# A change to a kernel

A Trainium2 kernel in Tile for eight cores. Each change is traced through the code before it is run; then its result is given, and at the end why.

## The inputs

From the reference program:

~~~python
kernel_name = 'mk_recurrent_d1_jaxref_r4_b1900b'
~~~

The reference program's inputs, by name, type and shape, before any split over the cores:

~~~text
L0_attn_x: bfloat16 [8, 1024, 256]
L0_attn_Wq: bfloat16 [256, 256]
L0_attn_Wk: bfloat16 [256, 256]
L0_attn_Wv: bfloat16 [256, 256]
L0_attn_Wo: bfloat16 [256, 256]
L0_attn_Wa: bfloat16 [256, 16]
L0_attn_ba: bfloat16 [16]
L0_attn_Wb: bfloat16 [256, 16]
L0_attn_bb: bfloat16 [16]
L0_attn_Wgd: bfloat16 [256, 128]
L0_attn_Wgu: bfloat16 [128, 256]
L0_attn_rms_w: bfloat16 [16, 16]
L0_attn_qcw: bfloat16 [256, 4]
L0_attn_qcb: bfloat16 [256]
L0_attn_kcw: bfloat16 [256, 4]
L0_attn_kcb: bfloat16 [256]
L0_attn_vcw: bfloat16 [256, 4]
L0_attn_vcb: bfloat16 [256]
L0_ffn_gate_w: bfloat16 [256, 8]
L0_ffn_w1: bfloat16 [8, 256, 512]
L0_ffn_b1: bfloat16 [8, 512]
L0_ffn_ln1_g: bfloat16 [8, 512]
L0_ffn_ln1_b: bfloat16 [8, 512]
L0_ffn_w2: bfloat16 [8, 512, 256]
L0_ffn_b2: bfloat16 [8, 256]
L0_ffn_ln_g: bfloat16 [256]
L0_ffn_ln_b: bfloat16 [256]
~~~

## The kernel

This version passes the check below. Parts that the changes do not touch are left out, as marked.

~~~python
import numpy as np
import concourse.bass as bass
import concourse.tile as tile
from concourse import mybir
from concourse.mybir import ActivationFunctionType as AF, AluOpType as ALU
F32 = mybir.dt.float32
BF = mybir.dt.bfloat16
U16 = mybir.dt.uint16
I32 = mybir.dt.int32
U32 = mybir.dt.uint32
AX = mybir.AxisListType
def input_shard_spec():
    return {"L0_attn_x": (("core_a", "core_b", "hbm"), None, None)}
def _consts():
    import ml_dtypes
    p = np.arange(128)
    c, t = p // 32, p % 32
    same = c[:, None] == c[None, :]
    tri_incl = (same & (t[:, None] <= t[None, :])).astype(np.float32)
    tri_excl = (same & (t[:, None] < t[None, :])).astype(np.float32)
    ind = (c[:, None] == np.arange(4)[None, :]).astype(np.float32)
    rep = lambda v: np.broadcast_to(np.asarray(v, np.float32)[None, :], (128, len(v)))
# ... lines 23 to 29 stand in the diff
    p64 = p % 64
    eye64 = (p64[:, None] == q[None, :]).astype(np.float32)
    eye32 = (t[:, None] == np.arange(32)[None, :]).astype(np.float32)
    samec = p64[:, None] // 32 == q[None, :] // 32
    strict = (samec & (p64[:, None] < q[None, :])).astype(np.float32)
    incl = (samec & (p64[:, None] <= q[None, :])).astype(np.float32)
    bfc = np.concatenate([ident, tri128, eye64, eye32, strict, strict, incl, incl], axis=1).astype(ml_dtypes.bfloat16)
# ... lines 37 to 42 left out
def kernel(tc, ins, outs):
# ... lines 44 to 54 left out
    P = {k[3:]: v[tuple(slice(None) for _ in v.shape)] for k, v in ins.items()}
    es = ExitStack()
    with es:
        sb = es.enter_context(tc.sbuf_pool(name="sb", bufs=1))
        eps_ = ExitStack()
# ... lines 60 to 68 stand in the diff
            return ps.tile([128, 1024], BF, name=name, tag="bank")
        def ibank(name="ibank"):
# ... lines 71 to 80 stand in the diff
            xh = wk.tile([128, n], F32, name=f"rsx{n}{tag}")
            u = wk.tile([128, n], F32, name=f"rsu{n}{tag}")
            e.tensor_scalar(y[:].bitcast(I32), x.bitcast(I32), -0.5, float(0x5F3759DF), op0=ALU.mult, op1=ALU.add)
            e.tensor_scalar(xh[:], x, -0.5, None, op0=ALU.mult)
            for it in range(iters):
                e.tensor_tensor(u[:], y[:], y[:], op=ALU.mult)
                e.tensor_tensor(u[:], u[:], xh[:], op=ALU.mult)
                e.scalar_tensor_tensor(out if it == iters - 1 else y[:], u[:], 1.5, y[:], op0=ALU.add, op1=ALU.mult)
# ... lines 89 to 95 left out
        for n, c in enumerate(("qcw", "kcw", "vcw")):
# ... lines 97 to 101 left out
        nc.sync.dma_start(out=Wab[:, :, 0:16], in_=P["attn_Wa"].rearrange("(k p) f -> p k f", p=128))
# ... lines 103 to 109 stand in the diff
        nc.sync.dma_start(out=brow[:, 784:800], in_=P["attn_bb"].unsqueeze(0))
        for n, c in enumerate(("qcb", "kcb", "vcb")):
            nc.sync.dma_start(out=brow[:, n * 256:(n + 1) * 256], in_=P["attn_" + c].unsqueeze(0))
# ... lines 113 to 138 left out
        ident, tri128, eye64, eye32 = bfc[:, 0:128], bfc[:, 128:256], bfc[:, 256:320], bfc[:, 320:352]
# ... lines 140 to 144 left out
        xnT = ea.tile([128, 2, 1027], BF, name="xnT")
# ... lines 146 to 151 stand in the diff
        vr = sb.tile([128, 8], F32, name="vr")
        xn = sb.tile([128, 8, 256], BF, name="xn")
        xT = ea.tile([128, 2, 1024], BF, name="xT")
        for hh in range(2):
# ... lines 156 to 162 left out
            for i in range(4 * hh, 4 * hh + 4):
                nc.vector.tensor_scalar(xn[:, i], xt[:, i], mv[:, i, 0:1], rstd[:, i:i + 1], op0=ALU.subtract, op1=ALU.mult)
        for hh in range(2):
            b = bankbf()
            for k in range(2):
                for i in range(4):
# ... lines 169 to 175 stand in the diff
            nc.scalar.copy(out=xT[:, :, hh * 512:hh * 512 + 512], in_=b[:].rearrange("p (k n) -> p k n", k=2))
# ... lines 177 to 188 left out
        be = sb.tile([128, 8, 16], F32, name="be")
        nc.vector.tensor_scalar(al[:], sab[:, :, 0:16], 0.1, 1.0, op0=ALU.max, op1=ALU.min)
        nc.vector.tensor_scalar(be[:], sab[:, :, 16:32], 1.0, None, op0=ALU.min)
        la = sb.tile([128, 8, 16], F32, name="la")
        nc.scalar.activation(la[:], al[:], AF.Ln)
        bg = bank("bg")
        laf = la[:].rearrange("p i h -> p (i h)")
# ... lines 196 to 200 left out
        nc.scalar.activation(ein[:].rearrange("p a b -> p (a b)"), bg[:, 0:256], AF.Exp)
# ... lines 202 to 214 stand in the diff
        nc.vector.tensor_tensor(beg[:], be[:], eng[:].rearrange("p (i h) -> p i h", h=16), op=ALU.mult)
        Wf = ea.tile([128, 4, 2, 768], BF, name="Wf")
        for t in range(4):
            cwb = wk.tile([128, 768], BF, name="cwb")
            for hh in range(2):
                b = ibank()
                for n in range(3):
                    nc.tensor.matmul(b[:, n * 128:(n + 1) * 128], cw[:, 3 * hh + n, t:t + 1].broadcast_to([128, 128]), ident, start=True, stop=True)
# ... lines 223 to 229 stand in the diff
        for k in range(2):
            nc.tensor.matmul(blg[:, 64:72], ones[:], gw[:, k], start=k == 0, stop=k == 1)
        sg = sb.tile([128, 8], F32, name="sg")
        nc.vector.tensor_copy(sg[:], blg[:, 64:72])
        lg = sb.tile([128, 8, 8], F32, name="lg")
        nc.vector.tensor_tensor(lg[:], mv[:, :, 0:1].broadcast_to([128, 8, 8]), sg[:].unsqueeze(1).broadcast_to([128, 8, 8]), op=ALU.mult)
        nc.vector.tensor_tensor(lg[:], blg[:, 0:64].rearrange("p (i e) -> p i e", e=8), lg[:], op=ALU.subtract)
# ... lines 237 to 246 left out
        for s_ in range(2):
            nc.vector.tensor_tensor(mask[s_][:], ixf[:, :, s_:s_ + 1].broadcast_to([128, 8, 8]), iota8.unsqueeze(1).broadcast_to([128, 8, 8]), op=ALU.is_equal)
# ... lines 249 to 251 left out
        bpos = hbank("bpos")
# ... lines 253 to 259 stand in the diff
        nc.vector.tensor_tensor(gt[:], bcnt[:, 0:8].unsqueeze(2).broadcast_to([128, 8, 8]), f32c[:, 268:276].unsqueeze(1).broadcast_to([128, 8, 8]), op=ALU.is_gt)
        nt_ = sb.tile([128, 8], F32, name="nt_")
        nc.vector.tensor_reduce(nt_[:], gt[:], axis=AX.X, op=ALU.add)
        en = sb.tile([128, 3, 8], F32, name="en")
        prev = nt_[:]
        for q, sh in enumerate((1, 2, 4)):
# ... lines 266 to 271 left out
        slot = sb.tile([128, 8, 8], F32, name="slot")
# ... lines 273 to 286 left out
        ohj = sb.tile([128, 24], BF, name="ohj")
        nc.vector.tensor_scalar(ohj[:, 0:23], ejf[:, 0:23], f32c[:, 335:336], None, op0=ALU.is_equal)
        for i in range(8):
            for s_ in range(2):
                sc = nc.gpsimd.indirect_dma_start(out=xd, out_offset=bass.IndirectOffsetOnAxis(ap=slot_i[:, s_, i:i + 1].bitcast(U32), axis=0), in_=xn[:, i], in_offset=None)
# ... lines 292 to 300 stand in the diff
        for f in range(4):
            nc.tensor.transpose(bt[:, f * 16:(f + 1) * 16], lgb[:, f * 128:(f + 1) * 128], ident[0:16, 0:16])
        lgT = sb.tile([128, 2, 8, 4], F32, name="lgT")
        nc.vector.tensor_copy(lgT[:].rearrange("p g e f -> p (g e) f"), bt[:, 0:64].rearrange("p (f n) -> p n f", f=4))
# ... lines 305 to 307 left out
        qk, VK, UW = [None] * 8, [None] * 8, [None] * 8
        sgd = sb.tile([128, 1024], BF, name="sgd")
        LP = [None] * 8
        X = [None] * 8
        def proj(q):
            for i in (2 * q, 2 * q + 1):
                b1 = bank()
                b2 = bank()
                qk[i] = wk.tile([128, 512], BF, name="qk", bufs=8)
                VK[i] = wk.tile([128, 2, 256], BF, name="VK", bufs=8)
                for (b, lo, n) in ((b1, 0, 512), (b2, 512, 256)):
                    nc.tensor.matmul(b[:, 0:n], ones[0:1, :], brow[0:1, lo:lo + n], start=True, stop=False)
                    for t in range(4):
                        for k in range(2):
# ... lines 322 to 329 stand in the diff
                b = bank()
# ... lines 331 to 333 left out
        def front(q):
            g2 = slice(2 * q, 2 * q + 2)
            ssf, rnf = ss[:, g2].rearrange("p i h -> p (i h)"), rn[:, g2].rearrange("p i h -> p (i h)")
            nc.vector.tensor_scalar(ssf, ssf, 1e-12, None, op0=ALU.max)
            rsqrt(rnf, ssf, 64)
            sQ = wk.tile([128, 2, 16], F32, name="sQ")
            sK1 = wk.tile([128, 2, 16], F32, name="sK1")
            sK2 = wk.tile([128, 2, 16], F32, name="sK2")
            nc.vector.tensor_tensor(sQ[:], rn[:, g2, 0:16], eiv[:, 0, g2], op=ALU.mult)
            nc.vector.scalar_tensor_tensor(sK1[:], rn[:, g2, 16:32], -1.0, eiv[:, 1, g2], op0=ALU.mult, op1=ALU.mult)
            nc.vector.tensor_tensor(sK2[:], rn[:, g2, 16:32], beg[:, g2], op=ALU.mult)
# ... lines 345 to 351 stand in the diff
                for hf in range(2):
                    nc.tensor.transpose(b[:, (hf * 2) * 128:(hf * 2 + 1) * 128], VK[i][:, 1, hf * 128:(hf + 1) * 128], ident)
                    nc.tensor.transpose(b[:, (hf * 2 + 1) * 128:(hf * 2 + 2) * 128], qk[i][:, hf * 128:(hf + 1) * 128], ident)
                    nc.tensor.transpose(b[:, (4 + hf) * 128:(5 + hf) * 128], qk[i][:, 256 + hf * 128:384 + hf * 128], ident)
                TQ = wk.tile([128, 4, 2, 128], BF, name="TQ")
                TK = wk.tile([128, 2, 128], BF, name="TK")
                nc.vector.tensor_copy(TK[:].rearrange("p a n -> p (a n)"), b[:, 512:768])
# ... lines 359 to 366 stand in the diff
                        hf, a, rr = n // 4, (n // 2) % 2, n % 2
                        a = a ^ rr
                        r = r2 * 2 + rr
# ... lines 370 to 375 stand in the diff
                    xo = XT[i][:, rh * 8:rh * 8 + 8].rearrange("p (a h) c -> p a h c", h=2)[:, :, :, 1::2]
                    lo = LP[i][:, 2 * rh:2 * rh + 2].rearrange("p r f (k h c) -> p (r f) k h c", k=2, h=2)[:, :, 0, :, 1::2]
                    nc.vector.copy_predicated(xo, mk[:, 0, 1::2].unsqueeze(1).unsqueeze(1).broadcast_to([128, 4, 2, 32]), lo)
        def hd(e):
            r, hf, hp = e // 4, (e // 2) % 2, e % 2
            return r, hf, hp, hf * 8 + r * 2 + hp
        A2 = (slice(0, 64), slice(64, 128))
        NM = [None] * 16
        MT = [None] * 16
# ... lines 385 to 395 stand in the diff
            def pt(i, e):
                r, hf, hp, h = hd(e)
                return LP[i][:, r, hf, 128 + hp * 64:192 + hp * 64]
            def prod(rh, lh, rhs):
                b = ibank()
                for e8 in range(8):
# ... lines 402 to 407 stand in the diff
                return ap.rearrange("p j (b s m) -> p j b s m", s=2, m=m)[:, :, :, s, :]
            def first(lv, i, rh):
                m = 2 << lv
                mm = half(mk[:, lv + 1].unsqueeze(1).broadcast_to([128, 8, 64]), 0, m)
                R = RI[lv][cnt[lv] % 3]
                cnt[lv] += 1
                b = prod(rh, lambda e: nl(i, e), lambda e: X[i][:, e])
                nc.vector.copy_predicated(half(R[:], 0, m), mm, half(b, 0, m))
                return R
            def second(lv, i, rh, R):
                m = 2 << lv
                es8 = slice(rh * 8, rh * 8 + 8)
                b3 = prod(rh, lambda e: R[:, e - rh * 8], lambda e: XT[i][:, e])
                if m < 8:
                    b2 = prod(rh, lambda e: XT[i][:, e], lambda e: R[:, e - rh * 8])
                    nc.scalar.copy(out=half(X[i][:, es8], 0, m), in_=half(b2, 0, m))
                nc.scalar.copy(out=half(XT[i][:, es8], 1, m), in_=half(b3, 1, m))
# ... lines 425 to 437 stand in the diff
                    h = hd(e)[3]
# ... lines 439 to 444 left out
            for i in vk:
# ... lines 446 to 458 stand in the diff
                for tl in range(2):
                    i = 2 * q + tl
                    for hf in range(2):
                        for r in range(4):
                            h0 = hf * 8 + r * 2
                            co = (tl * 2 + hf) * 64
                            nc.tensor.matmul(b[32 * r:32 * r + 32, co:co + 64], qk[i][pc, 256 + h0 * 16:288 + h0 * 16], UW[i][pc, h0:h0 + 2].rearrange("p h k d -> p k h d"), start=True, stop=True)
                nm = NM[q * 4 + c] = wk.tile([128, 2, 4, 32], BF, name="NM", bufs=8)
                gb = G[:, 4 * q:4 * q + 4, c].unsqueeze(2).broadcast_to([128, 4, 32])
                Gm = wk.tile([128, 4, 32], F32, name="Gm")
                GI = wk.tile([128, 4, 32], F32, name="GI")
                nc.gpsimd.tensor_tensor(Gm[:], gb, pairm.unsqueeze(1).broadcast_to([128, 4, 32]), op=ALU.mult)
                nc.gpsimd.tensor_tensor(GI[:], gb, eye32.unsqueeze(1).broadcast_to([128, 4, 32]), op=ALU.mult)
                gv = Gm[:].unsqueeze(2).broadcast_to([128, 4, 2, 32])
                nc.vector.tensor_tensor(nm[:].rearrange("p k a n -> p a k n"), b[:, 0:256].rearrange("p (a k n) -> p a k n", k=2, n=32), gv, op=ALU.mult)
                tm = wk.tile([128, 128], BF, name="tm", bufs=4)
# ... lines 475 to 480 stand in the diff
                qe = wk.tile([128, 256], BF, name="qe")
                nc.vector.tensor_tensor(qe[:].rearrange("p (h d) -> p h d", d=16), bv[:, :, 1], qk[i][:, 0:256].rearrange("p (h d) -> p h d", d=16), op=ALU.add)
                nc.scalar.copy(out=PU[i][:], in_=bv[:, :, 0])
                bt = bankbf()
# ... lines 485 to 490 stand in the diff
            for k in range(8 * q, min(8 * q + 8, 31)):
                i, c = k // 4, k % 4
                tl = i % 2
                b = bank()
                mt, nm = MT[q * 4 + c], NM[q * 4 + c]
                for hf in range(2):
                    for r in range(4):
# ... lines 498 to 503 stand in the diff
            for r in range(4):
                b = bank()
                pr = slice(32 * r, 32 * r + 32)
                for tl in range(2):
                    i = q * 2 + tl
                    for hf in range(2):
                        for c in range(4):
                            nc.tensor.matmul(b[32 * c:32 * c + 32, (tl * 2 + hf) * 32:(tl * 2 + hf) * 32 + 32], QE[i][pr, hf, 32 * c:32 * c + 32], S[i * 4 + c][pr, hf, :], start=True, stop=True)
# ... lines 512 to 517 stand in the diff
            so = wk.tile([128, 32], F32, name="so")
            nc.vector.tensor_reduce(so[:], sq[:].rearrange("p (h d) -> p h d", d=16), axis=AX.X, op=ALU.add)
            nc.vector.tensor_scalar(so[:], so[:], 1.0 / 16, 1e-6, op0=ALU.mult, op1=ALU.add)
            rsqrt(so[:], so[:], 32)
            og = wk.tile([128, 512], BF, name="og", bufs=1)
# ... lines 523 to 528 stand in the diff
                    nc.tensor.transpose(bt[:, (tl * 2 + k) * 128:(tl * 2 + k + 1) * 128], og2[:, tl * 256 + k * 128:tl * 256 + (k + 1) * 128], ident)
            oT = wk.tile([128, 512], BF, name="oT", bufs=1)
            nc.scalar.copy(out=oT[:], in_=bt[:, 0:512])
            by = bank()
            for tl in range(2):
                i = 2 * q + tl
                for k in range(2):
                    nc.tensor.matmul(by[:, tl * 256:(tl + 1) * 256], oT[:, (tl * 2 + k) * 128:(tl * 2 + k + 1) * 128], Wo2[:, k], start=k == 0, stop=k == 1)
                tmp = wk.tile([128, 256], BF, name="tmp", bufs=1)
# ... lines 538 to 549 stand in the diff
        eps_.close()
        lt = es.enter_context(tc.sbuf_pool(name="lt", bufs=1, reuse_waits="tile"))
# ... lines 552 to 556 left out
        for q in range(4):
# ... lines 558 to 561 left out
            nc.scalar.activation(tg[q][:].rearrange("p a f -> p (a f)"), b[:], AF.Tanh, scale=0.5)
        gf = []
        ejr = {}
        def ffn_h(j):
            if j % 2 == 0:
# ... lines 567 to 573 stand in the diff
                        if j == a == k == 0:
# ... lines 575 to 581 stand in the diff
            ea_ = nc.scalar.value_load(ej[0:1, j:j + 1], min_val=0, max_val=7)
            b = hbank()
            nc.tensor.matmul(b[:], ohj[:, j:j + 1].broadcast_to([128, 128]), b12[:, 0:512], start=True, stop=False)
            for k in range(2):
                nc.tensor.matmul(b[:], xgT[:, xo + k * 128:xo + (k + 1) * 128], w1f[:, bass.ds(e * 1024 + k * 512, 512)], start=False, stop=k == 1)
# ... lines 587 to 610 stand in the diff
            nc.scalar.copy(out=yg[:, j % 2], in_=by[:, 0:256])
            if j % 2 == 1 or j == 22:
                nt = j % 2 + 1
# ... lines 614 to 624 stand in the diff
            c1 = sb.tile([128, 8], F32, name="c1")
            c2 = sb.tile([128, 8], F32, name="c2")
            nc.scalar.activation(c1[:], dl[:], AF.Tanh, scale=0.5)
            nc.vector.tensor_scalar(c2[:], c1[:], -0.5, 0.5, op0=ALU.mult, op1=ALU.add)
            nc.vector.tensor_scalar(c1[:], c1[:], 0.5, 0.5, op0=ALU.mult, op1=ALU.add)
            y12 = lt.tile([128, 2, 8, 256], BF, name="y12")
            for i in range(8):
                for s_ in range(2):
                    nc.gpsimd.indirect_dma_start(out=y12[:, s_, i], out_offset=None, in_=yd, in_offset=bass.IndirectOffsetOnAxis(ap=slot_i[:, s_, i:i + 1].bitcast(U32), axis=0))
            gf[:] = [lt.tile([128, 256], BF, name=f"gf{i}") for i in range(8)]
# ... lines 635 to 641 stand in the diff
                nc.vector.bn_stats(hs[:], acc[:, i])
                nc.vector.bn_aggr(am[:, i], hs[:])
# ... lines 644 to 649 stand in the diff
                nc.vector.tensor_tensor(z[:], z[:], lngb[:, 1], op=ALU.add)
                th = wk.tile([128, 256], BF, name="th")
                nc.scalar.activation(th[:], z[:], AF.Tanh, scale=0.5)
# ... lines 653 to 679 stand in the diff
# ... lines 680 to 682 left out
~~~

## The check

Each version is built for the chip and then run in the instruction-level simulator with its race detector on. The run must end, and the outputs must be finite and agree with the reference within bounds. A version can fail by a data race, a semaphore race, a deadlock, NaN or inf, wrong values, a read of memory that it has not written, or a refusal by the build. The simulator fills memory that was never written with NaN and refuses most reads of bytes that still belong to an earlier tile. Tile gives a tile its slot at its first write; tiles of one tag take their slots in the order in which the code first writes them, while other ready work may be reordered; a deadlock over slots is found when the kernel is built.

## Change 1, to the kernel above

~~~diff
--- before.py
+++ after.py
@@ -23,7 +23,7 @@
     par = (p // 16) % 2
     pair = (par[:, None] == (np.arange(32) // 16)[None, :]).astype(np.float32)
     cols = np.stack([t < 16, t >= 16, par == 0, par == 1], axis=1).astype(np.float32)
-    f32c = np.concatenate([tri_incl, tri_excl, ind, rep(np.arange(8)), rep(128 * np.arange(8)), rep(np.arange(23)), cols, pair, p[:, None].astype(np.float32)], axis=1)
+    f32c = np.concatenate([tri_incl, tri_excl, ind, rep(np.arange(8)), rep(128 * np.arange(8)), rep(np.arange(23)), cols, pair, p[:, None].astype(np.float32), (p[:, None] == (p // 16)[None, :]).astype(np.float32)], axis=1)
     ident = np.eye(128, dtype=np.float32)
     tri128 = (p[:, None] < p[None, :]).astype(np.float32)
     q = np.arange(64)
@@ -60,9 +60,9 @@
         wk = es.enter_context(tc.sbuf_pool(name="wk", bufs=2))
         ea = eps_.enter_context(tc.sbuf_pool(name="ea", bufs=1))
         ps = es.enter_context(tc.psum_pool(name="ps", bufs=2))
-        ips = es.enter_context(tc.psum_pool(name="ips", bufs=3))
+        ips = es.enter_context(tc.psum_pool(name="ips", bufs=4))
         fps = es.enter_context(tc.psum_pool(name="fps", bufs=1))
-        hps = es.enter_context(tc.psum_pool(name="hps", bufs=2))
+        hps = es.enter_context(tc.psum_pool(name="hps", bufs=1))
         def bank(name="bank"):
             return ps.tile([128, 512], F32, name=name, tag="bank")
         def bankbf(name="bankbf"):
@@ -71,10 +71,12 @@
             return ips.tile([128, 512], F32, name=name, tag="ibank")
         def hbank(name="hbank"):
             return hps.tile([128, 512], F32, name=name, tag="hbank")
-        def fbank(name="fbank"):
-            return fps.tile([128, 512], F32, name=name, tag="fbank")
-        def fbankbf(name="fbankbf"):
-            return fps.tile([128, 1024], BF, name=name, tag="fbank")
+        fb = fps.tile([128, 512], F32, name="fb")
+        zt_v, y_v = fb[:, 0:256].bitcast(BF), fb[:, 256:512]
+        def ztbank():
+            return zt_v
+        def ybank():
+            return y_v
         def rsqrt(out, x, n, tag="", iters=2):
             e = nc.vector
             y = wk.tile([128, n], F32, name=f"rsy{n}{tag}")
@@ -103,7 +105,7 @@
         nc.sync.dma_start(out=Wab[:, :, 16:32], in_=P["attn_Wb"].rearrange("(k p) f -> p k f", p=128))
         for n, w in enumerate(("Wq", "Wk", "Wv")):
             nc.sync.dma_start(out=Wq[:, :, n * 256:(n + 1) * 256], in_=P["attn_" + w].rearrange("(k p) f -> p k f", p=128))
-        f32c = sb.tile([128, 336], F32, name="f32c")
+        f32c = sb.tile([128, 464], F32, name="f32c")
         nc.sync.dma_start(out=f32c[:], in_=f32c_d)
         brow = ea.tile([1, 800], BF, name="brow")
         nc.sync.dma_start(out=brow[:, 768:784], in_=P["attn_ba"].unsqueeze(0))
@@ -146,6 +148,14 @@
         nc.gpsimd.memset(xnT[:, :, 0:3], 0.0)
         XT = [None] * 8
         RI = [[sb.tile([128, 8, 64], BF, name=f"RI{l}{b}") for b in range(3)] for l in range(3)]
+        def xt_preset(i):
+            XT[i] = wk.tile([128, 16, 64], BF, name="XT", bufs=4)
+            nc.gpsimd.tensor_copy(XT[i][:], eye64.unsqueeze(1).broadcast_to([128, 16, 64]))
+        for i in range(4):
+            xt_preset(i)
+        for l in range(3):
+            for b_ in range(3):
+                nc.gpsimd.tensor_copy(RI[l][b_][:], eye64.unsqueeze(1).broadcast_to([128, 8, 64]))
         st = sb.tile([128, 8, 6], F32, name="st")
         mv = sb.tile([128, 8, 2], F32, name="mv")
         rstd = sb.tile([128, 8], F32, name="rstd")
@@ -169,7 +179,7 @@
                     nc.tensor.transpose(b[:, (k * 4 + i) * 128:(k * 4 + i + 1) * 128], xn[:, hh * 4 + i, k * 128:(k + 1) * 128], ident)
             nc.vector.tensor_copy(xnT[:, :, 3 + hh * 512:3 + hh * 512 + 512], b[:].rearrange("p (k n) -> p k n", k=2))
         for hh in range(2):
-            b = fbankbf()
+            b = ips.tile([128, 1024], BF, name="xTb", tag="ibank")
             for k in range(2):
                 for i in range(4):
                     nc.tensor.transpose(b[:, (k * 4 + i) * 128:(k * 4 + i + 1) * 128], xt[:, hh * 4 + i, k * 128:(k + 1) * 128], ident)
@@ -202,13 +212,13 @@
         nc.scalar.activation(eng[:], bg[:, 0:128], AF.Exp, scale=-1.0)
         bgc = hbank("bgc")
         for i in range(8):
-            if i % 2 == 0:
-                lab2 = wk.tile([128, 2, 16, 16], F32, name="lab", tag="X", bufs=3)
-                nc.gpsimd.tensor_copy(lab2[:].rearrange("p a h d -> p (a h) d"), la[:, i:i + 2].rearrange("p a h -> p (a h)").unsqueeze(2).broadcast_to([128, 32, 16]))
-            lab = lab2[:, i % 2]
             for hf in range(2):
                 c0 = (i * 2 + hf) * 4
-                nc.tensor.matmul(bgc[:, c0:c0 + 4], lab[:, hf * 8:hf * 8 + 8, :].rearrange("p h d -> p (h d)"), f32c[:, 256:260], start=True, stop=True)
+                nc.tensor.matmul(bgc[0:8, c0:c0 + 4], la[:, i, hf * 8:hf * 8 + 8], f32c[:, 256:260], start=True, stop=True)
+        csum = sb.tile([8, 64], F32, name="csum")
+        nc.vector.tensor_copy(csum[:], bgc[0:8, 0:64])
+        bgc = ips.tile([128, 512], F32, name="bgc2", tag="ibank")
+        nc.tensor.matmul(bgc[:, 0:64], f32c[0:8, 336:464], csum[:], start=True, stop=True)
         nc.scalar.activation(G[:].rearrange("p a c -> p (a c)"), bgc[:, 0:64], AF.Exp)
         eiv = ein[:].rearrange("p a (i h) -> p a i h", h=16)
         beg = sb.tile([128, 8, 16], F32, name="beg")
@@ -223,7 +233,7 @@
                 nc.scalar.copy(out=cwb[:, hh * 384:(hh + 1) * 384], in_=b[:, 0:384])
             for k in range(2):
                 (nc.vector, nc.gpsimd)[t // 3].tensor_tensor(Wf[:, t, k], Wq[:, k], cwb[:], op=ALU.mult)
-        blg = fbank("blg")
+        blg = ybank()
         for i in range(8):
             for k in range(2):
                 nc.tensor.matmul(blg[:, i * 8:(i + 1) * 8], xT[:, k, i * 128:(i + 1) * 128], gw[:, k], start=k == 0, stop=k == 1)
@@ -253,7 +263,7 @@
         nc.tensor.matmul(bpos[:, 0:64], tri128, selv, start=True, stop=False)
         for i in range(7):
             nc.tensor.matmul(bpos[:, (i + 1) * 8:64], ones[:], sel[:, i].unsqueeze(1).broadcast_to([128, 7 - i, 8]), start=False, stop=i == 6)
-        bcnt = hbank("bcnt")
+        bcnt = ybank()
         for i in range(8):
             nc.tensor.matmul(bcnt[:, 0:8], ones[:], sel[:, i], start=i == 0, stop=i == 7)
         gt = sb.tile([128, 8, 8], F32, name="gt")
@@ -292,9 +302,6 @@
                 tc.declare_no_dep(sc.ins, group="scatter", reason="rows are distinct")
                 tc.add_to_no_dep_group("scatter", sc.ins)
         xdr = xd.rearrange("(n p) d -> p n d", p=128)
-        for l in range(3):
-            for b_ in range(3):
-                nc.gpsimd.tensor_copy(RI[l][b_][:], eye64.unsqueeze(1).broadcast_to([128, 8, 64]))
         Wo2 = sb.tile([128, 2, 256], BF, name="Wo2")
         rwf = sb.tile([128, 2], F32, name="rwf")
         bt = hps.tile([128, 1024], BF, name="btg", tag="hbank")
@@ -322,8 +329,8 @@
                             nc.tensor.matmul(b[:, 0:n], xnT[:, k, i * 128 + t:i * 128 + t + 128], Wf[:, t, k, lo:lo + n], start=False, stop=(t == 3 and k == 1))
                 nc.scalar.activation(qk[i][:], b1[:], AF.Silu)
                 nc.scalar.activation(VK[i][:, 0], b2[:, 0:256], AF.Silu)
-                sq = wk.tile([128, 512], BF, name="sq", bufs=1)
-                nc.gpsimd.tensor_tensor(sq[:], qk[i][:], qk[i][:], op=ALU.mult)
+                sq = wk.tile([128, 512], BF, name="sq")
+                nc.scalar.activation(sq[:], qk[i][:], AF.Square)
                 nc.vector.tensor_reduce(ss[:, i], sq[:].rearrange("p (h d) -> p h d", d=16), axis=AX.X, op=ALU.add)
             if q % 2 == 1:
                 hh = q // 2
@@ -345,7 +352,7 @@
             for i in (2 * q, 2 * q + 1):
                 z3 = lambda ap: ap.rearrange("p (h d) -> p h d", d=16)
                 bc = lambda s_: s_[:, i - 2 * q].unsqueeze(2).broadcast_to([128, 16, 16])
-                nc.gpsimd.tensor_tensor(z3(qk[i][:, 0:256]), z3(qk[i][:, 0:256]), bc(sQ), op=ALU.mult)
+                (nc.vector if q == 0 else nc.gpsimd).tensor_tensor(z3(qk[i][:, 0:256]), z3(qk[i][:, 0:256]), bc(sQ), op=ALU.mult)
                 nc.vector.tensor_tensor(z3(VK[i][:, 1]), z3(qk[i][:, 256:512]), bc(sK1), op=ALU.mult)
                 nc.vector.tensor_tensor(z3(qk[i][:, 256:512]), z3(qk[i][:, 256:512]), bc(sK2), op=ALU.mult)
                 b = bankbf()
@@ -359,8 +366,8 @@
                 for hp in range(2):
                     nc.scalar.activation(TQ[:, :, hp, :], b[:, 0:512].rearrange("p (a n) -> p a n", a=4), AF.Copy, scale=par[hp])
                 LP[i] = wk.tile([128, 4, 2, 256], BF, name="LP", bufs=4)
-                XT[i] = wk.tile([128, 16, 64], BF, name="XT", bufs=4)
-                nc.gpsimd.tensor_copy(XT[i][:], eye64.unsqueeze(1).broadcast_to([128, 16, 64]))
+                if XT[i] is None:
+                    xt_preset(i)
                 for r2 in range(2):
                     bs = [bank(), bank()]
                     for n in range(8):
@@ -370,6 +377,7 @@
                         pr = slice(32 * r, 32 * r + 32)
                         pa = slice(64 * a, 64 * a + 64)
                         nc.tensor.matmul(bs[rr][pa, hf * 256:(hf + 1) * 256], TK[pr, hf, pa], TQ[pr, 2 * hf:2 * hf + 2, :, pa], start=True, stop=True)
+                    yield
                     for rr in range(2):
                         nc.vector.tensor_tensor(LP[i][:, r2 * 2 + rr], bs[rr][:].rearrange("p (f n) -> p f n", f=2), LPmask.unsqueeze(1).broadcast_to([128, 2, 256]), op=ALU.mult)
                 for rh in range(2):
@@ -385,11 +393,8 @@
         PU = [sb.tile([128, 16, 16], BF, name=f"PU{i}") for i in range(8)]
         QE = [sb.tile([128, 2, 128], BF, name=f"QE{i}") for i in range(8)]
         cnt = [0] * 3
-        def inv(q):
+        def helpers(q):
             units = [(i, rh) for i in (2 * q, 2 * q + 1) for rh in range(2)]
-            for i in (2 * q, 2 * q + 1):
-                X[i] = wk.tile([128, 16, 64], BF, name="X", tag="X", bufs=3)
-                UW[i] = wk.tile([128, 16, 2, 16], BF, name="UW", bufs=4)
             def nl(i, e):
                 r, hf, hp, h = hd(e)
                 return LP[i][:, r, hf, hp * 64:hp * 64 + 64]
@@ -402,6 +407,12 @@
                     for pa in A2:
                         nc.tensor.matmul(b[pa, e8 * 64:e8 * 64 + 64], lh(rh * 8 + e8)[pa], rhs(rh * 8 + e8)[pa], start=True, stop=True)
                 return b[:].rearrange("p (j c) -> p j c", j=8)
+            return units, nl, pt, prod
+        def invA(q):
+            units, nl, pt, prod = helpers(q)
+            for i in (2 * q, 2 * q + 1):
+                X[i] = wk.tile([128, 16, 64], BF, name="X", tag="X", bufs=3)
+                UW[i] = wk.tile([128, 16, 2, 16], BF, name="UW", bufs=4)
             def xinit(i, rh):
                 nc.vector.transpose(X[i][:, rh * 8:rh * 8 + 8].rearrange("p j c -> p (j c)"), XT[i][:, rh * 8:rh * 8 + 8].rearrange("p j c -> p (j c)"))
             def half(ap, s, m):
@@ -425,13 +436,15 @@
             steps = [(lv, i, rh) for lv in range(3) for (i, rh) in units]
             for u in units:
                 xinit(*u)
-            pend = [(steps[0], first(*steps[0]))]
+            pend = [(st_, first(*st_)) for st_ in steps[:2]]
             for n in range(len(steps)):
-                if n + 1 < len(steps):
-                    pend.append((steps[n + 1], first(*steps[n + 1])))
+                if n + 2 < len(steps):
+                    pend.append((steps[n + 2], first(*steps[n + 2])))
                 st_, R = pend.pop(0)
                 second(*st_, R)
                 yield
+        def invB(q):
+            units, nl, pt, prod = helpers(q)
             def solve(i, lh, rhs, km=False):
                 b = ibank()
                 for e in range(16):
@@ -446,13 +459,16 @@
                 b = solve(i, lambda e: XT[i][:, e], lambda h: vk[i][:, h])
                 Z[i] = wk.tile([128, 512], BF, name="Z")
                 nc.scalar.activation(Z[i][:], b[:], AF.Copy, scale=rowlo)
+                yield
             for i in vk:
                 b = solve(i, lambda e: nl(i, e), lambda h: Z[i][:, h * 32:h * 32 + 32], km=True)
                 Y[i] = wk.tile([128, 512], BF, name="Y")
                 nc.vector.scalar_tensor_tensor(Y[i][:], b[:], rowhi, VK[i][:].rearrange("p k n -> p (k n)"), op0=ALU.mult, op1=ALU.add)
+                yield
             for i in vk:
                 b = solve(i, lambda e: XT[i][:, e], lambda h: Y[i][:].rearrange("p (k n) -> p k n", k=2)[:, :, h * 16:h * 16 + 16])
                 nc.scalar.copy(out=UW[i][:].rearrange("p h k d -> p (h k d)"), in_=b[:])
+                yield
             for c in range(4):
                 b = bank()
                 pc = slice(32 * c, 32 * c + 32)
@@ -475,6 +491,7 @@
                 nc.gpsimd.tensor_tensor(tm[:].rearrange("p (a n) -> p a n", n=32), nm[:, 1], GI[:], op=ALU.add)
                 mt = MT[q * 4 + c] = wk.tile([128, 128], BF, name="MT", bufs=8)
                 nc.vector.transpose(mt[:], tm[:])
+                yield
             for i in vk:
                 b = solve(i, lambda e: pt(i, e), lambda h: UW[i][:, h].rearrange("p k d -> p (k d)"))
                 bv = b[:].rearrange("p (h k d) -> p h k d", k=2, d=16)
@@ -485,6 +502,7 @@
                 for hf in range(2):
                     nc.tensor.transpose(bt[:, hf * 128:(hf + 1) * 128], qe[:, hf * 128:(hf + 1) * 128], ident)
                 nc.scalar.copy(out=QE[i][:].rearrange("p a n -> p (a n)"), in_=bt[:, 0:256])
+                yield
         S = [sb.tile([128, 2, 32], BF, name=f"S{k}") for k in range(32)]
         nc.vector.memset(S[0][:], 0.0)
         def chain(q):
@@ -498,6 +516,7 @@
                         pr = slice(32 * r, 32 * r + 32)
                         co = (tl * 2 + hf) * 32
                         nc.tensor.matmul(b[pr, hf * 32:hf * 32 + 32], mt[pr, co:co + 32], S[k][pr, hf, :], start=True, stop=True)
+                yield
                 nc.vector.tensor_tensor(S[k + 1][:], b[:, 0:64].rearrange("p (a n) -> p a n", a=2), nm[:, 0, tl * 2:tl * 2 + 2], op=ALU.add)
         def outp(q):
             O = wk.tile([128, 2, 2, 4, 32], BF, name="O", bufs=1)
@@ -512,6 +531,7 @@
                 for tl in range(2):
                     nc.vector.tensor_tensor(O[:, tl, :, r, :], b[:, tl * 64:tl * 64 + 64].rearrange("p (b n) -> p b n", b=2),
                                             PU[q * 2 + tl][:].rearrange("p (f r h) d -> p f r (h d)", r=4, f=2)[:, :, r], op=ALU.add)
+            yield
             Of = O[:].rearrange("p a b r n -> p (a b r n)")
             sq = wk.tile([128, 512], BF, name="sqo", bufs=1)
             nc.vector.tensor_tensor(sq[:], Of, Of, op=ALU.mult)
@@ -523,6 +543,7 @@
             nc.vector.scalar_tensor_tensor(og[:], tg[q][:].rearrange("p a f -> p (a f)"), 1.0, Of, op0=ALU.add, op1=ALU.mult)
             og2 = og
             nc.vector.tensor_tensor(og2[:].rearrange("p (h d) -> p h d", d=16), og[:].rearrange("p (h d) -> p h d", d=16), so[:].unsqueeze(2).broadcast_to([128, 32, 16]), op=ALU.mult)
+            yield
             bt = bankbf()
             for tl in range(2):
                 for k in range(2):
@@ -538,12 +559,24 @@
                 nc.vector.tensor_tensor(tmp[:], by[:, tl * 256:(tl + 1) * 256], gf[i][:], op=ALU.mult)
                 nc.vector.tensor_tensor(res[:, i], tmp[:], xt[:, i], op=ALU.add)
             nc.sync.dma_start(out=mine_d.rearrange("(n p) d -> p n d", p=128)[:, 2 * q:2 * q + 2], in_=res[:, 2 * q:2 * q + 2])
+        def drain(*gs):
+            for g in gs:
+                for _ in g:
+                    pass
+        def mix(g, *hs):
+            for _ in g:
+                for h, n in hs:
+                    for _ in range(n):
+                        next(h, None)
+        def seq(*gs):
+            for g in gs:
+                yield from g
         proj(0)
-        front(0)
         proj(1)
+        drain(front(0))
         proj(2)
         proj(3)
-        front(1)
+        drain(front(1))
         nc.vector.tensor_scalar(rwf[:], rw[:], 0.5, None, op0=ALU.mult)
         for k in range(2):
             nc.gpsimd.tensor_scalar(Wo2[:, k], Wo[:, k], rwf[:, k:k + 1], None, op0=ALU.mult)
@@ -567,7 +600,7 @@
                 nt = min(2, 23 - j)
                 xg = wk.tile([128, 2, 256], BF, name="xg")
                 nc.sync.dma_start(out=xg[:, 0:nt], in_=xdr[:, j:j + nt])
-                bt = fbankbf()
+                bt = ztbank()
                 for a in range(nt):
                     for k in range(2):
                         tr = nc.tensor.transpose(bt[:, (a * 2 + k) * 128:(a * 2 + k + 1) * 128], xg[:, a, k * 128:(k + 1) * 128], ident)
@@ -575,7 +608,7 @@
                             tc.keep_in_program_order(tr)
                 ejr["x"] = xgT = wk.tile([128, 512], BF, name="xgT")
                 nc.scalar.copy(out=xgT[:, 0:nt * 256], in_=bt[:, 0:nt * 256])
-                ejr["y"] = wk.tile([128, 2, 256], BF, name="yg")
+                ejr["y"] = wk.tile([128, 2, 256], BF, name="yg", bufs=3)
             xgT = ejr["x"]
             xo = (j % 2) * 256
             e = nc.tensor.value_load(ej[0:1, j:j + 1], min_val=0, max_val=7)
@@ -587,24 +620,27 @@
             hs = wk.tile([128, 6], F32, name="hs")
             hm = wk.tile([128, 2], F32, name="hm")
             hr = wk.tile([128, 1], F32, name="hr")
+            hb = wk.tile([128, 512], BF, name="hb")
             nc.vector.bn_stats(hs[:], b[:])
+            nc.scalar.copy(out=hb[:], in_=b[:])
             nc.vector.bn_aggr(hm[:], hs[:])
             nc.vector.tensor_scalar(hm[:, 1:2], hm[:, 1:2], 1e-5, None, op0=ALU.add)
             rsqrt(hr[:], hm[:, 1:2], 1)
-            nb = wk.tile([128, 1], F32, name="nb")
-            nc.vector.scalar_tensor_tensor(nb[:], hm[:, 0:1], -1.0, hr[:], op0=ALU.mult, op1=ALU.mult)
             z = wk.tile([128, 512], BF, name="z", bufs=3)
-            nc.scalar.activation(z[:], b[:], AF.Identity, scale=hr[:], bias=nb[:])
+            nc.vector.tensor_scalar(z[:], hb[:], hm[:, 0:1], hr[:], op0=ALU.subtract, op1=ALU.mult)
             return e, ea_, z, ejr["y"]
         def ffn_y(j, e, ea_, z, yg):
-            bz = fbankbf()
+            bz = ztbank()
             oh = ohj[:, j:j + 1].broadcast_to([128, 128])
             for f in range(4):
                 nc.tensor.transpose(bz[:, f * 128:(f + 1) * 128], z[:, f * 128:(f + 1) * 128], ident)
             hT = wk.tile([128, 512], BF, name="hT")
             for f in range(4):
                 nc.scalar.activation(hT[:, f * 128:(f + 1) * 128], bz[:, f * 128:(f + 1) * 128], AF.Gelu, scale=lgTf[:, bass.ds(ea_ * 4 + f, 1)], bias=lgTf[:, bass.ds(ea_ * 4 + 32 + f, 1)])
-            by = fbank()
+            return j, e, hT, yg
+        def ffn_o(j, e, hT, yg):
+            oh = ohj[:, j:j + 1].broadcast_to([128, 128])
+            by = ybank()
             nc.tensor.matmul(by[:, 0:256], oh, b12[:, 512:768], start=True, stop=False)
             for f in range(4):
                 nc.tensor.matmul(by[:, 0:256], hT[:, f * 128:(f + 1) * 128], w2f[:, bass.ds(e * 1024 + f * 256, 256)], start=False, stop=f == 3)
@@ -614,11 +650,15 @@
                 nc.sync.dma_start(out=yd.rearrange("(n p) d -> p n d", p=128)[:, j + 1 - nt:j + 1], in_=yg[:, 0:nt])
         def ffn():
             st_ = ffn_h(0)
+            o = None
             for j in range(23):
                 nx = ffn_h(j + 1) if j < 22 else None
-                ffn_y(j, *st_)
-                st_ = nx
+                o2 = ffn_y(j, *st_)
+                if o is not None:
+                    ffn_o(*o)
+                o, st_ = o2, nx
                 yield
+            ffn_o(*o)
         def ffn_fin():
             dl = sb.tile([128, 8], F32, name="dl")
             nc.vector.tensor_tensor(dl[:], m8[:, :, 0], m8[:, :, 1], op=ALU.subtract)
@@ -635,7 +675,10 @@
             acc = lt.tile([128, 8, 256], BF, name="acc")
             am = sb.tile([128, 8, 2], F32, name="am")
             ar = sb.tile([128, 8], F32, name="ar")
+            yield
             for i in range(8):
+                if i % 2 == 0 and i:
+                    yield
                 nc.vector.scalar_tensor_tensor(acc[:, i], y12[:, 0, i], c1[:, i:i + 1], xn[:, i], op0=ALU.mult, op1=ALU.add)
                 nc.vector.scalar_tensor_tensor(acc[:, i], y12[:, 1, i], c2[:, i:i + 1], acc[:, i], op0=ALU.mult, op1=ALU.add)
                 hs = wk.tile([128, 6], F32, name="hs")
@@ -644,6 +687,8 @@
             nc.vector.tensor_scalar(am[:, :, 1], am[:, :, 1], 1e-5, None, op0=ALU.add)
             rsqrt(ar[:], am[:, :, 1], 8)
             for i in range(8):
+                if i % 2 == 0:
+                    yield
                 z = wk.tile([128, 256], BF, name="zf")
                 nc.vector.tensor_scalar(z[:], acc[:, i], am[:, i, 0:1], ar[:, i:i + 1], op0=ALU.subtract, op1=ALU.mult)
                 nc.vector.tensor_tensor(z[:], z[:], lngb[:, 0], op=ALU.mult)
@@ -653,27 +698,24 @@
                 nc.vector.tensor_scalar(th[:], th[:], 0.5, 0.5, op0=ALU.mult, op1=ALU.add)
                 nc.vector.tensor_tensor(gf[i][:], z[:], th[:], op=ALU.mult)
         F = ffn()
-        def run(g, nf):
-            for n, _ in enumerate(g):
-                for _ in range(nf):
-                    next(F, None)
-        run(inv(0), 0)
-        front(2)
-        run(inv(1), 1)
-        chain(0)
-        front(3)
-        run(inv(2), 1)
-        for _ in F:
-            pass
-        chain(1)
-        ffn_fin()
-        run(inv(3), 0)
-        outp(0)
-        chain(2)
-        outp(1)
-        chain(3)
-        outp(2)
-        outp(3)
+        FF = ffn_fin()
+        mix(invA(0), (F, 1))
+        B = seq(invB(0), front(2))
+        mix(invA(1), (F, 1), (B, 2))
+        drain(B)
+        B = seq(invB(1), front(3), chain(0), chain(1))
+        mix(invA(2), (F, 1), (B, 2))
+        drain(B, F)
+        OG = seq(FF, outp(0))
+        B = seq(invB(2), chain(2))
+        mix(invA(3), (B, 1), (OG, 1))
+        drain(B)
+        OG = seq(OG, outp(1))
+        mix(invB(3), (OG, 1))
+        C = chain(3)
+        OG = seq(OG, outp(2))
+        mix(C, (OG, 1))
+        drain(OG, outp(3))
         _finish(tc, nc, mine_d, all_d, outs)
 def _finish(tc, nc, mine_d, all_d, outs):
     from concourse.kernels.custom_comms.mesh import tile_mesh_allgather_device
~~~

### Trace

1. The diff, hunk by hunk.
 - `_consts`: `f32c` gains 128 columns (336 to 464).
 - PSUM pools: `ips` 3 to 4, `hps` 2 to 1; `fbank`/`fbankbf` give way to one lasting tile `fb` with views `zt_v` and `y_v`.
 - `xt_preset` for XT[0..3] and the `RI` presets move forward.
 - The `xT` transposes go to tag `ibank`; `lab` goes; `bgc` becomes [8, 64], then `csum`, then `bgc2`.
 - `blg` and `bcnt` use `ybank()`.
 - `sq` moves to ACT Square with 2 buffers; for q == 0 one multiply moves to VectorE.
 - `front`, `chain`, `outp`, `ffn_fin` become generators; `inv` splits into `invA`/`invB`; look-ahead becomes 2.
 - FFN: `hb` added, `nb` removed, `yg` 3 buffers, `ffn_o` split off and delayed by one trip.
 - A new schedule built from `drain`, `mix`, `seq`.

2. PSUM count. `ps` 2 + `ips` 4 + `fps` 1 + `hps` 1 = 8 banks, as 2+3+1+2 was. Each tile is 2 KiB, one bank. `zt_v` is 256 F32 seen as 512 BF (bytes 0 to 1023); `y_v` is bytes 1024 to 2047. `blg` reaches column 72 of 256, `by` 256, `bt`/`bz` 512 BF. All fit.

3. Head sums. The new constant is `p[:, None] == (p // 16)[None, :]`, so rows 0:8 give B[k, m] = 1 when m//16 = k. `bgc[0:8, c0:c0+4]` holds `la[:, i, hf*8:hf*8+8]`.T @ `ind`; `f32c[0:8, 336:464]` as stationary spreads csum[m//16] to partition m. The old `lab` repeated each head over 16 columns, so the value is the same. Every column 0 to 63 of partitions 0:8 is written (c0 = 0, 4, …, 60) before the `csum` copy. `start=True` clears bits, not data, so the earlier columns survive. Operands are F32 in SBUF, starting at partition 0.

4. `hps` with one slot. Printed order: `bgc`, `bpos`, `btg`, then each `ffn_h` bank. `bgc` dies at the `csum` copy. `bpos` and `bcnt` were live together, but `bcnt` now sits in `y_v`. `btg` needs `bpos` read, and `slot` is made before the scatter. The readers of `bpos` are in left-out lines; nothing printed makes them wait on `btg`.

5. Can the shared `fb` bank break the `by` sum? The Trainium skill's PSUM page states that a 2-byte transpose clears the bank's bits and that a later matmul without `first_mm` then overwrites. A zt transpose between the five matmuls of `by[:, 0:256]` would therefore lose the bias.
 Code order at trip j: `ffn_h(j+1)` (zt transposes if j+1 is even, then the ACT copy), `ffn_y(j)` (four transposes, four Gelu reads), `ffn_o(j-1)` (five matmuls, ACT copy to `yg`). No yield lies inside a group.
 Can scheduling interleave them? The two views belong to one tile, and Tile orders any same-bank pair of two engines within a tensor. `by`'s first matmul waits for Gelu(j), which waits for the transposes of j. The next zt transposes wait for `nc.scalar.copy(out=yg[:, j % 2], in_=by[:, 0:256])`, which waits for the fifth matmul. ACT accesses bracket every group, so no transpose enters. The same edges keep PE writes and ACT reads of that bank apart.
 `blg`'s groups are contiguous and are read before `bcnt`'s are written.

6. FFN tiles. At o(j), hT(j) and hT(j+1) are live: 2 slots. z(j) and z(j+1): 2 of 3. The `yg` pair for j = 0, 1 is first written at o(0), sent at o(1). `e` now lives from h(j) past h(j+2), so three PE values are held instead of two; the printed lines show no limit of that size. The last trip: j = 22, `nx` None, y(22), o(21), then `ffn_o(*o)` does 22 and sends nt = 1.

7. New z: `(hb - hm[:, 0:1]) * hr`, equal to the old scale and bias form. Both scalars are F32, as one instruction's two pointer scalars must be. `hb` is fully written from `b`. ACT and VectorE both read `b`'s bank; step 5's rule serializes them. BF16 rounding precedes a BF16 result, so the added error is small.

8. Look-ahead 2 in `invA`. At n = 0, R0 and R1 are held and R2 is made; second(0) follows. The next first is step 3, on RI slot 0, after second(0) in code. At n = 2, first(step 4), level 1 unit 0, needs second(step 0), emitted at n = 0. Last: at n = 11 only step 11 is left. Three slots per level hold three pending R's. `RI` contents come from the preset, moved to where `eye64` is already defined.

9. Slots of the rotating tags.
 - XT, 4 slots: XT[4] and XT[5] in `front(2)` need XT[0], XT[1], last read by `invB(0)`'s third solve; `seq(invB(0), front(2))` puts that first. XT[6], XT[7] follow `invB(1)`.
 - LP, 4 slots: last read is the `pt` solve at the end of `invB`, same order.
 - X, 3 slots: used in `invA` alone, so X[3] waits for X[0] of the finished `invA(0)`.
 - MT/NM, 8 slots: `invB(2)` writes 8..11 after `chain(0)` and `chain(1)` were drained.

10. Banks held across a yield. `front` yields with both `bs` banks unread, `chain` with one. During `front(2)` and `front(3)`, the others running are `invA` (`ibank`) and F (`hbank`, `fb`), with no "bank" tile; so `bs` faces no rival. `chain(3)` does run against `outp(2)`, whose r loop asks for "bank" tiles with chain's add later in code. Could that lock? The add reads `b`, `nm` and writes `S[k + 1]`; none depends on `outp(2)`, so it is ready work and frees the slot.

11. Order of producers. F gets 12 calls from `invA(0)` and 12 from `invA(1)`; its 23 yields and tail end at the 24th. FF, which gathers `yd`, starts after that. In the `invA(3)` mix OG gets 12 calls: FF takes 8 yields, then `outp(0)`, so `gf` is written before use. `outp(1)` needs S[8..15] from `chain(1)`; `outp(2)` needs S[16..23], drained; `outp(3)` needs S[31], which `chain(3)` makes at k = 30. `invA(2)` and `invA(3)` follow drained fronts.

12. Names. `invB` gets `units, nl, pt, prod` from `helpers`; `half`, `first`, `second`, `steps` stay in `invA`. `vk`, `Z`, `Y` and the body of `solve` stand in left-out lines within `invB`.

13. SBUF growth per partition: `f32c` 512, `csum` 256, `sq` 1024, `yg` 1024, `hb` 2048, about 4.75 KiB. The total cannot be formed with tiles left out.

14. Weighing. The riskiest new access is the `by` accumulation beside zt transposes in one bank; the ACT copy into `yg` and the Gelu reads, ordered by bank, close it. No printed line leads to a fault. What stays open is space and the left-out lines. The forecast is a pass.

Verdict before the run: it passes the check (chance of passing: 77 in 100).

### Result

The version passed the check.

## Why change 1 passed

A near version deadlocked:

~~~text
concourse.bass_interp.DeadlockException: Deadlock detected!
Tile bcnt_475 (needed by I-476, InstMatmult from kernel.py::268) is waiting for a slot of tag 'hbank' of pool 'hps' (bufs=1); all of that tag's slots are held by bpos_466.
Tile Gm_2497 (needed by I-2499, InstTensorTensor from kernel.py::477) is waiting for a slot of tag 'Gm' (without tag= or offset=, a tile's tag is its name) of pool 'wk' (bufs=2); all of that tag's slots are held by Gm_2443, Gm_2470.
Tile GI_2498 (needed by I-2500, InstTensorTensor from kernel.py::478) is waiting for a slot of tag 'GI' (without tag= or offset=, a tile's tag is its name) of pool 'wk' (bufs=2); all of that tag's slots are held by GI_2444, GI_2471.
[cut]
~~~

From that version to this one (the hunks that bear on the fault; 16 others are left out):

~~~diff
--- before.py
+++ after.py
@@ -264,5 +264,5 @@
         for i in range(7):
             nc.tensor.matmul(bpos[:, (i + 1) * 8:64], ones[:], sel[:, i].unsqueeze(1).broadcast_to([128, 7 - i, 8]), start=False, stop=i == 6)
-        bcnt = hbank("bcnt")
+        bcnt = ybank()
         for i in range(8):
             nc.tensor.matmul(bcnt[:, 0:8], ones[:], sel[:, i], start=i == 0, stop=i == 7)
~~~

The change cuts `hps` to `bufs=1`, so only one tile of tag `hbank` can live at a time. In the tile order printed for that tag, the point that could most easily break is `bpos`: `bcnt` is written while `bpos` still waits to be read. The line that keeps it right is `bcnt = ybank()`. `y_v` is a view of `fb`, a lasting tile of pool `fps`, so `bcnt` asks for no `hbank` slot. The earlier user of that view, `blg`, is read into `sg` and `lg` before `bcnt`'s matmuls in code order.

The near version still has `bcnt = hbank("bcnt")`. Its message names the pair: `bcnt_475` waits for a slot of `hbank`, all held by `bpos_466`. The rule comes from the message: a tile waits for a slot of its tag until a holder is released. For this to be a deadlock, the release of `bpos` must hang on something behind `bcnt`. Its readers are in left-out lines; likely they need the offsets that `gt`, `nt_` and `en` derive from `bcnt`.

The `Gm` and `GI` waits in the same message are likely consequences, because `bcnt` stands far earlier in the code. No run isolates those two waits.

On a chip. No chip run of this version is shown, and a pass in the simulator leaves that open.

The trace in hindsight. The forecast was right. Step 4 decided it: it saw that `bpos` and `bcnt` "were live together" and that `bcnt` had left the one-slot tag, which is exactly what the near version lacked. Step 14 nevertheless ranked the `by` accumulation in the shared bank as the riskiest access; the near version's run points to step 4's place instead.

No step that bears on the result is false, but three details are off. Step 11 takes all of S[8..15] from `chain(1)`; S[8] is written by `chain(0)` at k = 7, which the same drain covers. Step 10 counts F among the work running during `front(3)`; by step 11's own count F ends in the `invA(1)` mix. Step 7 reads as if two pointer scalars must be F32; the rule is that they share one dtype. Recounted: 8 banks, 24 calls to F for 23 yields and a tail, 12 calls to OG covering 8 yields of `ffn_fin`.

Step 4 rested on left-out readers of `bpos`, and step 12 on left-out bodies. The pass settles those for the simulator, along with the SBUF space step 13 could not total and the bank sharing of step 10.

To carry over. When a pool is cut to one slot per tag, list the tag's tiles in code order and check that no reader of one depends on the next one's write; for a pair that must live together, one cure is to move one of them to other memory, as `bcnt` was.
